# A change to a kernel

A Trainium2 kernel in raw Bass. Each change is traced through the code before it is run; then its result is given, and at the end why.

## The inputs

From the reference program:

~~~python
kernel_name = 'mk_gps_d1_gnn_r8_1d8c5e'
~~~

The reference program's inputs, by name, type and shape:

~~~text
x: float32 [2500, 1024]
src: int32 [42500]
dst: int32 [42500]
edge_weight: float32 [42500]
L0_gnn_W: float32 [1024, 1024]
L0_mix_Wq: float32 [1024, 1024]
L0_mix_bq: float32 [1024]
L0_mix_Wk: float32 [1024, 1024]
L0_mix_bk: float32 [1024]
L0_mix_Wv: float32 [1024, 1024]
L0_mix_bv: float32 [1024]
L0_mix_weights: float32 [16, 64, 64]
L0_ffn_w_gate: float32 [512, 1024]
L0_ffn_w_up: float32 [512, 1024]
L0_ffn_w_down: float32 [1024, 512]
~~~

## The kernel

This version passes the check below. Parts that the changes do not touch are left out, as marked.

~~~python
import numpy as np
import concourse.bass as bass
from concourse import mybir
F32 = mybir.dt.float32
F32R = mybir.dt.float32r
BF16 = mybir.dt.bfloat16
I32 = mybir.dt.int32
U32 = mybir.dt.uint32
ALU = mybir.AluOpType
ACT = mybir.ActivationFunctionType
AX = mybir.AxisListType
P = 128
NODES = 2500
EDGES = 42500
D = 1024
KT = D // P
INNER = 512
HEADS = 16
HD = D // HEADS
ROWS = 125
TILES = NODES // ROWS
GT = 4
GN = GT * ROWS
GROUPS = TILES // GT
LN_EPS = 1e-5
QUANT_EPS = 1e-5
ROUND = 1.5 * 2.0 ** 23
A_PITCH = 2560
CH_BLOCK = 8
PAIRS = CH_BLOCK // 2
FULL = EDGES // P
TAIL = EDGES - FULL * P
BLOCKS = (EDGES + P * CH_BLOCK - 1) // (P * CH_BLOCK)
# ... lines 34 to 42 stand in the diff
G_RIGHT = [(2, 256, 768, 0, 0), (2, 768, EXT, 1, 0), (7, 896, EXT, 1, 258), (3, 384, 896, 2, 0), (3, 896, EXT, 3, 0),
           (6, 768, EXT, 3, 130), (4, None, 256, 4, 0), (4, 640, EXT, 5, 0), (5, 640, EXT, 6, 0)]
LEFT_WIDTHS = (512, 386, 512, 386)
RIGHT_WIDTHS = (512, 388, 512, 388, 256, 386, 386)
# ... lines 47 to 53 left out
NL, NR = len(LEFT_WIDTHS), len(RIGHT_WIDTHS)
NB = NL + NR
GEV = [sum(len(s) for s in (LEFT_SCALES + RIGHT_SCALES)[:n + 1]) for n in range(NB)]
# ... lines 57 to 62 left out
assert sum(EDGE_PLAN) == BLOCKS * PAIRS
SBUF_AT = 16640
SMALL_AT = SBUF_AT
KEYS_AT = SMALL_AT + 4096
W_AT = KEYS_AT + 5 * 4 * ROWS_C
# ... lines 68 to 73 stand in the diff
    eng.dma_start(dst[cut:ROWS], src[cut:ROWS]).then_inc(sem, 16)
def layer_kernel(nc, x, src, dst, edge_weight, W, Wq, bq, Wk, bk, Wv, bv, mix_w, w_gate, w_up, w_down, out):
    A = [nc.dram_tensor(f"A_dense{m}", (A_PITCH, A_PITCH), F32).ap() for m in range(2)]
    key_d = nc.dram_tensor("key_rows", (ROWS_C, P), F32).ap()
# ... lines 78 to 82 left out
    wT_d = nc.dram_tensor("ternary", (12, P, D), BF16).ap()
    cursor = {}
    def zone(label, at, end):
        cursor[label] = at
        def put(name, shape, dt=F32):
            size = 2 if dt == BF16 else 4
            here = cursor[label]
            cursor[label] = here + (int(np.prod(shape[1:])) * size + 31) // 32 * 32
            assert cursor[label] <= end, (name, cursor[label], end)
            return nc.alloc_sbuf_tensor_at(name, shape, dt, offset=here)
        return put
    small = zone("small", SMALL_AT, KEYS_AT)
# ... lines 95 to 98 left out
    neg_round = small("neg_round", [P, 1])
    bias = small("bias", [P, 2, KT, 2])
# ... lines 101 to 110 left out
    wq_sc = small("wq_sc", [P, 3, 4])
# ... lines 112 to 116 left out
    keys = zone("keys", KEYS_AT, W_AT)
# ... lines 118 to 122 left out
    cell = zone("cells", KEYS_AT + 2 * 4 * ROWS_C, W_AT)("cell", [P, ROWS_C], U32)
    late_keys = zone("late_keys", KEYS_AT + 4 * ROWS_C, W_AT)
    s_all = late_keys("s_all", [P, TILES, HEADS])
    Aside = zone("late_pair", KEYS_AT + 2 * 4 * ROWS_C, W_AT)("Aside", [P, 2, GN])
    assert cursor["late_keys"] <= KEYS_AT + 2 * 4 * ROWS_C
    wz = zone("W", W_AT, S_AT)
    WH = wz("WH", [P, KT, D], F32R)
    WL = wz("WL", [P, KT, D], F32R)
    raw = zone("W1", W_AT, S_AT)("raw", [P, 2 * KT, EXT])
    w1 = zone("W1r", W_AT + 6 * 4 * EXT + 16, S_AT)
    XT = w1("XT", [P, GT, KT, ROWS])
    ring = zone("W1n", W_AT + 10 * 4 * EXT + 16, S_AT)("ring", [P, 3, 2, EXT], F32R)
    brow = zone("W1b", W_AT + 60 * D, S_AT)("brow", [P, D])
    X = zone("S1", S_AT, E_AT)("X", [P, TILES, D])
    split = zone("S2", S_AT, E_AT)("split", [P, KT, 2, EXT], F32R)
    th = zone("S2t", S_AT, E_AT)
# ... lines 139 to 141 left out
    assert cursor["S2t"] >= S_AT + 2 * KT * 4 * EXT
    stage = th("stage", [P, 2, D])
    turned = th("turned", [P, D])
    S = zone("S3", S_AT, E_AT)("S", [P, TILES, D])
    e1 = zone("E1", E_AT, END_AT)
# ... lines 147 to 149 left out
    zeros = e1("zeros", [P, A_PITCH // 5])
    at = cursor["E1"]
    e1g = zone("E1g", at, END_AT)
# ... lines 153 to 155 left out
    e1k = zone("E1k", at, at + 4 * NB * 512)
# ... lines 157 to 160 left out
    bdqk = (bdq, zone("E1f", at, END_AT)("bdk", [P, KT, P]))
    ex = zone("E1x", at, END_AT)("ex", [P, 2, D])
    zx = zone("E2x", at, END_AT)("zx", [P, 2, D])
    e2 = zone("E2", cursor["E2x"], END_AT)
    xt = e2("xt", [P, 2, KT, ROWS])
    xtH, xtL = zip(*[[e2(f"xt{x}{i}", [P, KT, ROWS], F32R) for x in "HL"] for i in range(2)])
    e2s = zone("E2s", cursor["E2x"], cursor["E2x"] + 4 * 4 * KT * ROWS)
    SH0, SL0, SH1 = [e2s(f"{n}_first", [P, D], F32R) for n in ("SH0", "SL0", "SH1")]
# ... lines 169 to 178 stand in the diff
    SH = w3("SH", [P, 2, D], F32R)
    SL = w3("SL", [P, 2, D], F32R)
    zr = w3("zr", [P, GT, D])
    rc = w3("rc", [P, 2, D])
    e3 = zone("E3", E_AT, END_AT)
    Araw = e3("Araw", [P, 2, GN])
    AH = [e3(f"AH{i}", [P, GN], F32R) for i in range(2)]
# ... lines 186 to 191 stand in the diff
    rqT = s6("rqT", [P, 2, KT, P], BF16)
    gate = s6("gate", [P, 2, INNER])
    hid = s6("hid", [P, 2, INNER])
    hq16 = s6("hq16", [P, 2, INNER], BF16)
# ... lines 196 to 200 left out
        return PS[:, 2 * slot:2 * slot + 2, :].rearrange("p b n -> p (b n)")
    def by_block(ap):
        return ap.rearrange("p (k n) -> p k n", k=KT)
    def sem(name):
# ... lines 205 to 217 stand in the diff
    s_tr0 = sem("s_tr0")
    s_bias = sem("s_bias")
    s_c5 = sem("s_c5")
    s_const = sem("s_const")
# ... lines 222 to 224 left out
    s_fT = sems("s_fT", 2)
    s_fabs = sem("s_fabs")
    s_fb = sem("s_fb")
    s_fc = sem("s_fc")
    s_fill = sem("s_fill")
    s_flags = sem("s_flags")
    s_fm = sem("s_fm")
    s_fout = sems("s_fout", 2)
    s_fq16 = sems("s_fq16", 2)
# ... lines 234 to 239 stand in the diff
    s_h6 = sem("s_h6")
    s_hi5 = sems("s_hi5", 2)
    s_hq = sems("s_hq", 2)
# ... lines 243 to 250 left out
    s_pe5 = sems("s_pe5", 2)
# ... lines 252 to 312 left out
    def edge_pair(dve, pair, uses, block_slot, i):
# ... lines 314 to 316 left out
        for c in range(2):
            col = bass.ds(pair * 2 + c, 1)
            nc.vector.scalar_tensor_tensor(junk[:, slot, 2 * c:2 * c + 2, :].rearrange("p a n -> p (a n)"), row,
                                           key[:, col], wrow, ALU.is_equal, ALU.mult, accum_out=wtot[:, col])
        nc.vector.scalar_tensor_tensor(junk[:, slot, 4, :], row[:, 0:P], key[:, bass.ds(pair * 2, 1)],
                                       earlier[:, 1, :], ALU.is_equal, ALU.mult,
                                       accum_out=dup[:, bass.ds(pair * 2, 1)])
        nc.vector.scalar_tensor_tensor(junk[:, slot, 5:7, :].rearrange("p a n -> p (a n)"), row,
                                       key[:, bass.ds(pair * 2 + 1, 1)],
                                       earlier[:, :, :].rearrange("p a n -> p (a n)"), ALU.is_equal, ALU.mult,
                                       accum_out=dup[:, bass.ds(pair * 2 + 1, 1)]).then_inc(s_pair[slot], 1)
    def edge_flags(dve, b):
        for k in range(2):
            dve.wait_ge(s_pair[k], (b + 1) * (PAIRS // 2))
        cols = bass.ds(b * CH_BLOCK, CH_BLOCK)
        nc.vector.scalar_tensor_tensor(dup[:, cols], dup[:, cols], 1.0, away[:, cols], ALU.min, ALU.mult).then_inc(s_flags, 1)
        dve.wait_ge(s_flags, b * 2 + 1)
        nc.vector.tensor_tensor(cell[:, cols], dup[:, cols], key[:, cols], ALU.add).then_inc(s_flags, 1)
    def matrix_of(pair):
# ... lines 336 to 349 stand in the diff
        order_in, order_out = across_blocks(in_)
        return nc.vector.transpose(order_out(out_), order_in)
    def store_turned(eng, dram, rows, sem):
        for a in range(4):
            eng.dma_start(dram.rearrange("(b i) (a f) -> a i b f", b=4, a=4)[a],
                          rows[a * 32:(a + 1) * 32, :].rearrange("p (b f) -> p b f", b=4)).then_inc(sem, 16)
    def store_halves(eng, dram, rows, sem, down):
        for a in range(4):
            for c in range(2):
                if down:
                    to = dram.rearrange("(b i) (c a f) -> c a i b f", b=4, c=2, a=4)[c, a]
                else:
                    to = dram.rearrange("(b i) (a c f) -> c a i b f", b=4, c=2, a=4)[c, a]
                eng.dma_start(to, rows[a * 32:(a + 1) * 32, :].rearrange("p (b c f) -> p b c f", b=4, c=2)[:, :, c]).then_inc(sem, 16)
    def wait_stage4(eng):
        for i in range(2):
            eng.wait_ge(s_zx[i], ZX_END)
            eng.wait_ge(s_xt[i], 16 * 3 * HALF)
            eng.wait_ge(s_xth[i], 3 * HALF)
# ... lines 369 to 375 stand in the diff
    V_LOAD, V_TURN = KT, KT + 2
    def v_by_row(j):
        return v_rows[j].rearrange("p (a k j) -> p a k j", a=4, j=32)
    def v_columns(W_part, j):
        return W_part[:, :, j * P:(j + 1) * P].rearrange("p k (a j) -> p a k j", a=4)
    def bank_ready(eng, pos):
        if pos >= 8 + NB:
            eng.wait_ge(s_bs, pos - 8 - NB + 1)
        elif pos >= 8:
            eng.wait_ge(s_gev, GEV[pos - 8])
    def bank_done(eng, n, b):
        if b == (NR if n % 2 else NL) - 1:
            eng.wait_ge(s_gm, (TILES, G_ITEMS, G_ITEMS + KT, G_ITEMS + 2 * KT, G_ITEMS + 3 * KT, ITEMS)[n])
        else:
            eng.wait_ge(s_bank, n // 2 * (NB - 2) + (NL - 1 if n % 2 else 0) + b + 1)
    def load_key_rows(eng, b, slot):
        for buf, dram in ((keyrow, key_d), (ewrow, ew_d)):
            eng.dma_start(buf[:, slot, :], dram[bass.ds(b * CH_BLOCK, CH_BLOCK), :].rearrange("(o c) p -> o (c p)", o=1)
                         .to_broadcast([P, CH_BLOCK * P])).then_inc(s_row[slot], 16)
# ... lines 395 to 397 left out
    def _(sp):
# ... lines 399 to 421 left out
        def load_raw(n, arrived):
            m, j = divmod(n, KT)
# ... lines 424 to 430 left out
        for i in range(GT):
            sp.wait_ge(s_xTout[i], 16 * GROUPS)
        for n in range(6, 10):
            load_raw(n, s_raw[1])
        def next_key_rows(first, last):
            for b in range(sum(EDGE_PLAN[:first]) // PAIRS, sum(EDGE_PLAN[:last]) // PAIRS):
# ... lines 437 to 450 left out
        def load_tile(t, i):
            sp.dma_start(xt[:, i].rearrange("p k r -> p (k r)"),
                         xnT_d[bass.ds(t, 1)].rearrange("o p k r -> (o p) (k r)")).then_inc(s_xt[i], 16)
# ... lines 454 to 481 left out
            sp.wait_ge(s_red[i], PASS)
            load_v_rows(i)
        for t in range(TILES):
# ... lines 485 to 491 stand in the diff
        load_v_rows(7)
        sp.wait_ge(s_vl, KT - 1)
        sp.dma_start(bvb[:, :], bv.rearrange("(o n) -> o n", o=1).to_broadcast([P, D])).then_inc(s_wT, 16)
        sp.wait_ge(s_vl, KT)
# ... lines 496 to 502 stand in the diff
            else:
                rows = w_down[2 * a * P:2 * (a + 1) * P, :].rearrange("(b p) n -> p b n", p=P)
                sp.dma_start(fwb[:, n % 2, :].rearrange("p (b n) -> p b n", b=2), rows).then_inc(s_fw[n % 2], 16)
        for i in range(2):
            load_x(i, i)
            load_rows(i)
        def load_A(s, g, i):
            for buf, mat in ((Araw, A[0]), (Aside, A[1])):
                sp.dma_start(buf[:, i, :], mat[bass.ds(s * ROWS, P), bass.ds(g * GN, GN)]).then_inc(s_Ar[i], 16)
        def load_next_A(hh):
            for i in range(2):
# ... lines 514 to 520 stand in the diff
            sp.wait_ge(s_xtl[i], h + 2 * HALF + 1)
            if not isinstance(h, int) or t + 2 < TILES:
# ... lines 523 to 566 stand in the diff
            sp.wait_ge(s_lo5[i], GROUPS * HALF)
            sp.wait_ge(s_pe5[i], GROUPS * HALF)
        sp.wait_ge(s_rout, 32 * (GROUPS - 1))
        def load_r(t, i):
            split_rows(sp, rt[:, i, :], r_d[bass.ds(t * ROWS, ROWS), :], s_zx[i])
        for i in range(2):
            load_r(i, i)
        def write_rows(t, h, i):
            sp.wait_ge(s_z[i], HALF + h + 1)
            split_rows(sp, out[bass.ds(t * ROWS, ROWS), :], fin[:, i, :], s_uout[i])
        with sp.Fori(0, (TILES - GT) // 2 - 1) as h:
# ... lines 578 to 591 left out
    def _(pool):
        pool.memset(wst[:, :], 0.0).then_inc(s_fill, 1)
        pool.memset(ew[:, :], 0.0).then_inc(s_fill, 1)
        pool.memset(ident[:, :], 0.0).then_inc(s_const, 1)
        pool.memset(earlier[:, :, :], 1.0).then_inc(s_const, 1)
        pool.memset(eps[:, :], LN_EPS).then_inc(s_const, 1)
        pool.memset(neg_round[:, :], -ROUND).then_inc(s_const, 1)
        pool.wait_ge(s_const, 4)
        pool.affine_select(out=ident[:, :], in_=ident[:, :], compare_op=ALU.not_equal, fill=1.0, base=0,
                           pattern=[[-1, P]], channel_multiplier=1).then_inc(s_const, 1)
        pool.affine_select(out=earlier[:, 1, :], in_=earlier[:, 1, :], compare_op=ALU.is_gt, fill=0.0, base=0,
                           pattern=[[-1, P]], channel_multiplier=1).then_inc(s_const, 1)
        for t in (key, away):
            pool.iota(t[:, :], [[0, ROWS_C // 2], [1, 2]], base=A_PITCH - 2, channel_multiplier=A_PITCH,
                      allow_small_or_imprecise_dtypes=True).then_inc(s_fill, 1)
# ... lines 607 to 612 stand in the diff
            m = matrix_of(pair)
            if pair % PAIRS == 0:
                pool.wait_ge(s_flags, pair // PAIRS * 2 + 2)
            if turns[m]:
                for c in range(2):
                    pool.wait_ge(s_sc[m][c], turns[m] * 16)
            turns[m] += 1
            for col in range(2 * pair, min(2 * pair + 2, COLS)):
                c = col % 2
                pool.indirect_dma_start(cells[m], bass.IndirectOffsetOnAxis(cell[:, col:col + 1], 0),
                                        wtot[:, col:col + 1], None, compute_op=ALU.add).then_inc(s_sc[m][c], 16)
        pool.wait_ge(s_const, 8)
# ... lines 625 to 640 stand in the diff
            cols = slice(a, b)
            act.wait_ge(s_st, b)
            nc.scalar.activation(std[0:ROWS, cols], mv[0:ROWS, cols, 1], ACT.Sqrt, bias=eps[0:ROWS, :]).then_inc(s_std, 1)
        def high_of_rows(n):
# ... lines 645 to 661 left out
        act.wait_ge(s_const, 4)
# ... lines 663 to 666 left out
        for n in range(TILES):
# ... lines 668 to 684 left out
            if n == 5:
                act.wait_ge(s_tr0, 4)
                act.wait_ge(s_pad, 4)
                nc.scalar.activation(bias[:, :, :, 0], PS[:, 6, 0:2 * KT].rearrange("p (m j) -> p m j", m=2),
# ... lines 689 to 695 left out
            high_of_rows(n)
        def high_of_weights(m, j):
            n = m * KT + j
            act.wait_ge(s_raw[0 if n < 6 else 1 if n < 10 else 2], 32 + 16 * (4 if 6 <= n < 10 else 6))
# ... lines 700 to 709 stand in the diff
        nc.scalar.activation(raw[:, 0:KT, D:EXT], bias[:, 0], ACT.Copy).then_inc(s_ev0, 1)
        act.wait_ge(s_ev0, 5)
        act.wait_ge(s_lo, G_ITEMS)
        for j in range(2):
# ... lines 714 to 718 left out
        nc.scalar.activation(raw[:, KT:2 * KT, D:EXT], bias[:, 1], ACT.Copy).then_inc(s_ev0, 1)
# ... lines 720 to 728 left out
        def high_of_tile(i, m):
            act.wait_ge(s_xt[i], m * 16 + 16)
            act.wait_ge(s_mm[i], m)
            nc.scalar.activation(xtH[i][:, :, :], xt[:, i], ACT.Copy).then_inc(s_xth[i], 1)
        norm_of(1)
        for k in range(KT):
            act.wait_ge(s_fold, k + 1)
            nc.scalar.activation(TH[:, k, :], two_banks(1 + k % 3), ACT.Copy).then_inc(s_fh, 1)
            if k == 2:
                high_of_tile(0, 0)
# ... lines 739 to 742 left out
        for t in range(TILES):
            i = t % 2
            high_of_tile(1 - i, t // 2 + i)
# ... lines 746 to 750 left out
        def sources_out(h, i):
            act.wait_ge(s_mm[i], h + PASS + 1)
            nc.scalar.activation(S[0:ROWS, bass.ds(h * 2 + i, 1), :].rearrange("p o n -> p (o n)"),
                                 two_banks(i)[0:ROWS], ACT.Copy).then_inc(s_supev[i], 1)
        with act.Fori(0, HALF - 1) as h:
            for i in range(2):
                high_of_tile(1 - i, h + PASS + i)
# ... lines 758 to 761 left out
        def sums_of_weights(t):
            for a in range(2):
                act.wait_ge(s_fw[a], t * 16 + 16)
                nc.scalar.activation(fqb[:, a, :], fwb[:, a, :], ACT.Abs,
                                     accum_out=wabs[:, bass.ds(t * 2 + a, 1)]).then_inc(s_fabs, 1)
        high_of_tile(1, HALF - 1 + PASS)
# ... lines 768 to 770 left out
        sources_out(HALF - 1, 0)
        high_of_tile(0, HALF + PASS)
        sources_out(HALF - 1, 1)
# ... lines 774 to 793 stand in the diff
                sh = first_S[i][0][0:ROWS, :]
            act.wait_ge(s_pe5[i], m)
            nc.scalar.activation(sh, S[0:ROWS, bass.ds(s, 1), :].rearrange("p o n -> p (o n)"),
# ... lines 797 to 802 left out
        def deviation(g):
            act.wait_ge(s_rmv, g + 1)
            nc.scalar.activation(std[0:ROWS, 0:GT], group_mv[0:ROWS, :, 1], ACT.Sqrt, bias=eps[0:ROWS, :]).then_inc(s_std, 1)
        def integers(g, d):
            act.wait_ge(s_rq[d % 2], g * (GT // 2) + d // 2 + 1)
            nc.scalar.activation(rq16[0:ROWS, bass.ds(g * GT + d, 1), :].rearrange("p o n -> p (o n)"),
                                 rc[0:ROWS, d % 2, :], ACT.Identity, bias=neg_round[0:ROWS, :]).then_inc(s_rq16[d % 2], 1)
        act.wait_ge(s_mm[0], 3 * HALF)
# ... lines 811 to 818 stand in the diff
            high_of_pair(g, 0)
            high_of_pair(g, 1)
            deviation(g - 1)
# ... lines 822 to 830 left out
            with act.Fori(2 + GT, HALF) as h:
# ... lines 832 to 836 left out
        def silu_gate(t, i, m):
            act.wait_ge(s_acc[2 * i], GROUPS + m + 1)
            act.wait_ge(s_h[i], m)
            nc.scalar.activation(gate[0:ROWS, i, :], PS[0:ROWS, 2 * i, :], ACT.Silu,
                                 scale=g_back[0:ROWS, bass.ds(t, 1)]).then_inc(s_gate[i], 1)
        def ffn_tile(h, i):
            act.wait_ge(s_hq[i], h + 1)
            act.wait_ge(s_xtr[i], HALF + h)
            nc.scalar.activation(hq16[0:ROWS, i, :], hid[0:ROWS, i, :], ACT.Identity,
                                 bias=neg_round[0:ROWS, :]).then_inc(s_hq16[i], 1)
# ... lines 847 to 860 left out
        for t in range(TILES):
# ... lines 862 to 866 left out
            if t == 1:
                deviation(GROUPS - 1)
            if t in ROUNDED_AT:
                integers(GROUPS - 1, ROUNDED_AT.index(t))
    @block.vector
    def _(dve):
# ... lines 873 to 875 left out
        nc.vector.memset(bias[:, :, :, 1], 0.0).then_inc(s_pad, 1)
# ... lines 877 to 886 left out
        def normalise(a, b):
# ... lines 888 to 892 left out
            for t in range(a, b):
                nc.vector.tensor_scalar(X[0:ROWS, t, :], X[0:ROWS, t, :], mv[0:ROWS, t, 0:1], rstd[0:ROWS, t:t + 1],
                                        ALU.subtract, ALU.mult).then_inc(s_xn, 1)
# ... lines 896 to 899 left out
        def edge_keys():
            dve.wait_ge(s_fill, 4)
            dve.wait_ge(s_edges, 64)
            nc.vector.scalar_tensor_tensor(key[:, 0:FULL], iedge[:, 0, 0:FULL], float(A_PITCH), iedge[:, 1, 0:FULL],
                                           ALU.mult, ALU.add).then_inc(s_key, 1)
            nc.vector.scalar_tensor_tensor(key[0:TAIL, FULL:FULL + 1], iedge[0:TAIL, 0, FULL:FULL + 1], float(A_PITCH),
                                           iedge[0:TAIL, 1, FULL:FULL + 1], ALU.mult, ALU.add).then_inc(s_key, 1)
# ... lines 907 to 925 left out
        def edges(step):
            for pair in range(done[0], done[0] + EDGE_PLAN[step]):
                b, i = divmod(pair, PAIRS)
                if i == 0:
                    dve.wait_ge(s_row[b % 2], 32 * (b // 2 + 1))
                edge_pair(dve, pair, pair // 2, b % 2, i)
# ... lines 932 to 934 left out
        dve.wait_ge(s_const, 6)
# ... lines 936 to 942 left out
        def weigh(m, right):
            for b, n in enumerate(RIGHT_WIDTHS if right else LEFT_WIDTHS):
                bank_done(dve, 2 + 2 * m + right, b)
                at = b + right * NL
                o = PS[:, ((1 + m) * NB + at) % 8, 0:n]
                nc.vector.scalar_tensor_tensor(o, o, 1.0, Gs[:, at, 0:n], ALU.mult, ALU.mult,
                                               accum_out=parts[:, m, at:at + 1]).then_inc(s_bs, 1)
# ... lines 950 to 954 left out
        def sum_of_parts(m):
            dve.wait_ge(s_bs, (m + 1) * NB)
            dve.wait_ge(s_rs, 2)
            nc.vector.tensor_reduce(norms[:, 0, m:m + 1], parts[:, m, :], AX.X, ALU.add).then_inc(s_norm, 1)
        def scaled_maps(m):
# ... lines 960 to 963 left out
            for half in (slice(0, KT // 2), slice(KT // 2, KT)):
                nc.vector.tensor_scalar(bdqk[m][:, half].rearrange("p k n -> p (k n)"),
                                        bd[:, half].rearrange("p k n -> p (k n)"),
                                        norms[:, 2, m:m + 1], None, ALU.mult).then_inc(s_bdq, 1)
            nc.vector.tensor_tensor(norms[:, 3, m:m + 1], total, norms[:, 2, m:m + 1], ALU.mult).then_inc(s_norm, 1)
            dve.wait_ge(s_norm, n + 5)
            nc.vector.tensor_tensor(norms[:, 3, m:m + 1], norms[:, 3, m:m + 1], norms[:, 2, m:m + 1],
                                    ALU.mult).then_inc(s_norm, 1)
# ... lines 972 to 976 left out
        for m in range(2):
            nc.vector.scalar_tensor_tensor(squares[:, m], bias[:, m, :, 0], float(NODES), bias[:, m, :, 0], ALU.mult, ALU.mult,
# ... lines 979 to 1001 left out
        nc.vector.tensor_scalar(norms[:, 5, :], norms[:, 4, :], HD ** -0.5, None, ALU.mult).then_inc(s_norm, 1)
        dve.wait_ge(s_norm, 14)
        nc.vector.tensor_tensor(norms[:, 6, 0:1], norms[:, 5, 0:1], norms[:, 5, 1:2], ALU.mult).then_inc(s_norm, 1)
        dve.wait_ge(s_norm, 15)
        dve.wait_ge(s_bb, 2)
        for t in range(TILES):
# ... lines 1008 to 1015 left out
            nc.vector.tensor_tensor(ex[0:ROWS, i, :], two_banks(i)[0:ROWS], bb[0:ROWS, :], ALU.add).then_inc(s_ta[i], 1)
            edges(STEP_T + t)
            dve.wait_ge(s_ex[i], t // 2 + 1)
            nc.vector.tensor_reduce(s_all[0:ROWS, t, :], ex[0:ROWS, i, :].rearrange("p (h n) -> p h n", h=HEADS), AX.X,
                                    ALU.add).then_inc(s_red[i], 1)
            j = t - V_TURN
            if 0 <= j < KT:
# ... lines 1023 to 1025 left out
                turn_blocks(turned[:, :], stage[:, j % 2, :]).then_inc(s_vtr, 1)
        for i in range(2):
            dve.wait_ge(s_red[i], PASS)
        nc.vector.tensor_scalar(s_all[0:ROWS], s_all[0:ROWS], norms[0:ROWS, 6, 0:1], None, ALU.mult).then_inc(s_rs, 1)
# ... lines 1030 to 1035 left out
                for j in range(KT // 2):
                    low_of_block(j)
            low_of_tile(1 - i, PASS + t // 2 + i)
            edges(STEP_W + t)
# ... lines 1040 to 1046 stand in the diff
        dve.wait_ge(s_wT, 16)
        def stage4_tile(h, i):
            t = h * 2 + i
            v = two_banks(i)[0:ROWS]
            v_heads = v.rearrange("p (h n) -> p h n", h=HEADS)
            dve.wait_ge(s_mm[i], h + 2 * HALF + 1)
            nc.vector.tensor_tensor(v, v, bvb[0:ROWS, :], ALU.add).then_inc(s_vc, 1)
            for step, sums in enumerate((s_all, rs_all)):
                dve.wait_ge(s_vc, t * 3 + 1 + step)
                nc.vector.tensor_tensor(v_heads, v_heads, sums[0:ROWS, bass.ds(t, 1), :].rearrange("p o n -> p (o n)")[:, :, None]
                                        .to_broadcast([ROWS, HEADS, HD]), ALU.mult).then_inc(s_vc, 1)
            dve.wait_ge(s_vc, t * 3 + 3)
            dve.wait_ge(s_zx[i], h * 32 + 32)
            nc.vector.tensor_tensor(zx[0:ROWS, i, :], v, zx[0:ROWS, i, :], ALU.add).then_inc(s_z[i], 1)
        stage4_tile(0, 0)
        low_of_tile(0, 1 + 2 * HALF)
        stage4_tile(0, 1)
        for i in range(2):
            low_of_tile(1 - i, 1 + 2 * HALF + i)
            stage4_tile(1, i)
        low_of_tile(1, 2 + 2 * HALF)
        stage4_tile(2, 0)
        low_of_tile(0, 3 + 2 * HALF)
        dve.wait_ge(s_fabs, 12)
        nc.vector.tensor_reduce(wsum[:, :], wabs[:, :].rearrange("p (f a) -> p f a", f=3), AX.X, ALU.add).then_inc(s_fs, 1)
        stage4_tile(2, 1)
        dve.wait_ge(s_ftot, 1)
        nc.vector.tensor_scalar(wq_sc[:, :, 0], PS[:, 4, 0:3], 1.0 / (INNER * D), QUANT_EPS, ALU.mult, ALU.max).then_inc(s_fc, 1)
        dve.wait_ge(s_fc, 1)
# ... lines 1076 to 1095 stand in the diff
            dve.wait_ge(s_Ar[i], m * 32 + 32)
            nc.vector.tensor_tensor(Araw[0:ROWS, i, :], Araw[0:ROWS, i, :], Aside[0:ROWS, i, :], ALU.add).then_inc(s_Asum[i], 1)
            dve.wait_ge(s_s[i], m + 1)
            sh, sl = SH[0:ROWS, i, :], SL[0:ROWS, i, :]
            if isinstance(m, int) and m == 0:
                sh, sl = (b[0:ROWS, :] for b in first_S[i])
            nc.vector.tensor_tensor(sl, S[0:ROWS, bass.ds(s, 1), :].rearrange("p o n -> p (o n)"), sh.bitcast(F32), ALU.subtract)
            dve.wait_ge(s_hi5[i], m + 1)
            nc.vector.tensor_tensor(AL[i][0:ROWS, :], Araw[0:ROWS, i, :], AH[i][0:ROWS, :].bitcast(F32),
                                    ALU.subtract).then_inc(s_lo5[i], 1)
        def low_of_pair(g, h):
            for i in range(2):
                low_of_sources(h * 2 + i, i, g * HALF + h)
        def add_z(g):
            dve.wait_ge(s_zin, g * 32 + 32)
            for d in ORDER:
                if d != ORDER[-1]:
                    dve.wait_ge(s_acc[d], g + 1)
                else:
                    dve.wait_ge(s_pe5[1], g * HALF + HALF)
                nc.vector.tensor_tensor(zr[0:ROWS, d, :], two_banks(d)[0:ROWS], zr[0:ROWS, d, :], ALU.add).then_inc(s_r[d], 1)
# ... lines 1117 to 1121 left out
        def row_moments(g):
            dve.wait_ge(s_stc, 8 * GROUPS + g * 8 + 8)
# ... lines 1124 to 1134 left out
        def largest_r(g, d):
# ... lines 1136 to 1138 left out
            nc.vector.tensor_scalar(c, zr[0:ROWS, d, :], group_mv[0:ROWS, d, 0:1], rstd[0:ROWS, d:d + 1],
                                    ALU.subtract, ALU.mult).then_inc(s_c5, 1)
            dve.wait_ge(s_c5, g * GT + d + 1)
            nc.vector.tensor_reduce(f_sc[0:ROWS, d:d + 1], c, AX.X, ALU.max, apply_absolute_value=True).then_inc(s_f6, 1)
        def round_r(g, d):
            i, n = d % 2, (g * GT + d) * 4
            c, back = rc[0:ROWS, i, :], x_back[0:ROWS, bass.ds(g * GT + d, 1)]
            dve.wait_ge(s_f6, n + 1)
            nc.vector.tensor_scalar(back, f_sc[0:ROWS, d:d + 1], QUANT_EPS, 1.0 / 127.0, ALU.max, ALU.mult).then_inc(s_f6, 1)
# ... lines 1148 to 1150 left out
            dve.wait_ge(s_f6, n + 3)
            nc.vector.tensor_scalar(c, c, f_sc[0:ROWS, d:d + 1], 127.0, ALU.mult, ALU.min).then_inc(s_f6, 1)
            dve.wait_ge(s_f6, n + 4)
            nc.vector.tensor_scalar(c, c, -128.0, ROUND, ALU.max, ALU.add).then_inc(s_rq[i], 1)
# ... lines 1155 to 1162 stand in the diff
            low_of_sources(1, 1, g * HALF)
            row_stats(g - 1, ORDER[:2])
            low_of_sources(2, 0, g * HALF + 1)
            row_stats(g - 1, ORDER[2:])
            row_moments(g - 1)
            low_of_sources(3, 1, g * HALF + 1)
            inverse_deviation(g - 1)
            for d in range(GT):
                quantise_r(g - 1, d)
                low_of_pair(g, 2 + d)
            with dve.Fori(2 + GT, HALF) as h:
                low_of_pair(g, h)
        def scales_back(tiles):
            nc.vector.tensor_scalar(u_back[0:ROWS, tiles], x_back[0:ROWS, tiles], wq_sc[0:ROWS, 1, 2:3], None, ALU.mult)
            nc.vector.tensor_scalar(g_back[0:ROWS, tiles], x_back[0:ROWS, tiles], wq_sc[0:ROWS, 0, 2:3], None,
                                    ALU.mult).then_inc(s_fb, 1)
        def hidden(h, i, at=None):
            t = h * 2 + i
            sc, hh = h_sc[0:ROWS, i if at is None else at, :], hid[0:ROWS, i, :]
# ... lines 1182 to 1185 left out
            nc.vector.scalar_tensor_tensor(hh, PS[0:ROWS, 2 * i + 1, :], u_back[0:ROWS, bass.ds(t, 1)], gate[0:ROWS, i, :],
                                           ALU.mult, ALU.mult).then_inc(s_h[i], 1)
            dve.wait_ge(s_h[i], h + 1)
            nc.vector.tensor_reduce(sc[:, 0:1], hh, AX.X, ALU.max, apply_absolute_value=True).then_inc(s_h6, 1)
            dve.wait_ge(s_h6, n + 1)
            nc.vector.tensor_scalar(sc[:, 0:1], sc[:, 0:1], QUANT_EPS, 1.0 / 127.0, ALU.max, ALU.mult).then_inc(s_h6, 1)
            dve.wait_ge(s_h6, n + 2)
            nc.vector.reciprocal(sc[:, 1:2], sc[:, 0:1]).then_inc(s_h6, 1)
            nc.vector.tensor_tensor(sc[:, 2:3], sc[:, 0:1], wq_sc[0:ROWS, 2, 2:3], ALU.mult).then_inc(s_h6, 1)
            dve.wait_ge(s_h6, n + 4)
            nc.vector.tensor_scalar(hh, hh, sc[:, 1:2], 127.0, ALU.mult, ALU.min).then_inc(s_h6, 1)
            dve.wait_ge(s_h6, n + 5)
            nc.vector.tensor_scalar(hh, hh, -128.0, ROUND, ALU.max, ALU.add).then_inc(s_hq[i], 1)
        def add_down(t, bank=4):
            h, i = divmod(t, 2)
            at = i if t + 1 < TILES else 2
            dve.wait_ge(s_uout[i], h * 32)
            if t < TILES - GT:
                dve.wait_ge(s_zx[i], ZX_END + h * 32 + 32)
                rows = rt[0:ROWS, i, :]
            else:
                rows = zr[0:ROWS, t - (TILES - GT), :]
            if t + 1 < TILES:
                dve.wait_ge(s_u[i], h + 1)
                nc.vector.scalar_tensor_tensor(fin[0:ROWS, i, :], PS[0:ROWS, bank:bank + 2, :].rearrange("p b n -> p (b n)"),
                                               h_sc[0:ROWS, at, 2:3], rows, ALU.mult, ALU.add).then_inc(s_z[i], 1)
            else:
                for c in range(2):
                    cols = slice(c * 512, (c + 1) * 512)
                    dve.wait_ge(s_u[i], h + 1 + c)
                    nc.vector.scalar_tensor_tensor(fin[0:ROWS, i, cols], PS[0:ROWS, bank + c, :], h_sc[0:ROWS, at, 2:3],
                                                   rows[:, cols], ALU.mult, ALU.add).then_inc(s_z[i], 1)
        dve.wait_ge(s_rq[1], (TILES - GT) // 2)
        scales_back(slice(0, TILES - GT))
        add_z(GROUPS - 1)
        row_stats(GROUPS - 1, ORDER[:2])
        dve.wait_ge(s_fb, 1)
        hidden(0, 0)
        row_stats(GROUPS - 1, ORDER[2:])
        row_moments(GROUPS - 1)
        for t in range(1, TILES - GT - 2):
            hidden(t // 2, t % 2)
            add_down(t - 1)
            if t == 2:
                inverse_deviation(GROUPS - 1)
            if t + 1 in ROUNDED_AT:
                largest_r(GROUPS - 1, ROUNDED_AT.index(t + 1))
            if t in ROUNDED_AT:
                round_r(GROUPS - 1, ROUNDED_AT.index(t))
# ... lines 1235 to 1245 left out
    def _(pe):
        def transposes(slot, rows):
            for k in range(KT):
                last = nc.tensor.transpose(by_block(two_banks(slot))[:, k, :], rows[:, k * P:(k + 1) * P], ident[:, :])
            return last
        def gram(n, hi, lo, first, last_one):
# ... lines 1252 to 1254 left out
            for s, (i, a, b, bank, at) in enumerate(segments):
# ... lines 1256 to 1260 left out
                if a is None:
                    o = PS[:, (base + bank) % 8, at:at + 2 * P].rearrange("p (a n) -> p a n", a=2)
                    rh, rl = (v[:, 0:D].rearrange("p (a n) -> p a n", a=2)[:, :, 0:P] for v in (hi, lo))
                else:
                    o = PS[:, (base + bank) % 8, at:at + b - a]
# ... lines 1266 to 1272 left out
        pe.wait_ge(s_const, 6)
# ... lines 1274 to 1341 left out
        def map_of_bias():
            for j in range(KT):
                for m in range(2):
                    last = nc.tensor.matmul(by_block(two_banks(3))[:, j, :], bias[:, m, j, 0:1].to_broadcast([P, P]),
# ... lines 1346 to 1350 left out
        def tile_products(i, wh, wl, ready=None):
            for k in range(KT):
                if ready is not None:
# ... lines 1354 to 1366 left out
        with pe.Fori(1, HALF) as h:
# ... lines 1368 to 1381 left out
        with pe.Fori(1, HALF - 1) as h:
# ... lines 1383 to 1400 left out
        with pe.Fori(1, 3) as h:
# ... lines 1402 to 1407 left out
        pe.wait_ge(s_const, 7)
        with pe.Fori(3, HALF) as h:
# ... lines 1410 to 1414 left out
        pe.wait_ge(s_fc, 3)
        def sources(g, i, m, first, last_one, ends=False):
            pe.wait_ge(s_lo5[i], m + 1)
            sh, sl = SH[0:ROWS, i, :], SL[0:ROWS, i, :]
            if isinstance(m, int) and m == 0:
                sh, sl = (b[0:ROWS, :] for b in first_S[i])
            for d in ORDER:
# ... lines 1422 to 1425 left out
                rows = slice(d * ROWS, (d + 1) * ROWS)
                for c in range(2):
                    cols = slice(c * 512, (c + 1) * 512)
                    last = product3(PS[0:ROWS, 2 * d + c, :], AH[i][0:ROWS, rows], AL[i][0:ROWS, rows],
# ... lines 1430 to 1432 left out
                if ends and d == ORDER[2]:
                    for n in range(2):
                        pe.wait_ge(s_rq16[n], (TILES - GT) // 2)
                    pe.wait_ge(s_r[ORDER[0]], GROUPS)
                    rows_across(0, 0, X_BANK[0])
            last.then_inc(s_pe5[i], 1)
        def aggregate(g, ends=False):
            for i in range(2):
                sources(g, i, g * HALF, i == 0, False)
            with pe.Fori(1, HALF - 1) as h:
# ... lines 1443 to 1452 left out
        def rows_across(t, i, bank):
            for k in range(KT):
                last = nc.tensor.transpose(PS16[:, bank, k * P:k * P + ROWS],
                                           rq16[0:ROWS, bass.ds(t, 1), k * P:(k + 1) * P].rearrange("p o n -> p (o n)"),
# ... lines 1457 to 1459 left out
        with pe.Fori(1, GROUPS - 1) as g:
            aggregate(g)
        aggregate(GROUPS - 1, True)
# ... lines 1463 to 1466 left out
        def gate_up(i, m, hidden_of=None):
            pe.wait_ge(s_rqT[i], m + 1)
            pe.wait_ge(s_h[i], m)
            for c in range(2):
                for k in range(KT):
                    if hidden_of is not None and c == 1 and k == KT // 2:
# ... lines 1473 to 1505 left out
        pe.wait_ge(s_r[2], GROUPS)
# ... lines 1507 to 1509 left out
        for d in (1, 3):
            pe.wait_ge(s_r[d], GROUPS)
        ffn_tile(0, 0)
        ffn_tile(0, 1)
        with pe.Fori(1, (TILES - GT - 2) // 2) as h:
# ... lines 1515 to 1547 left out
~~~

## The check

Each version is built for the chip and then run in the instruction-level simulator with its race detector on. The run must end, and the outputs must be finite and agree with the reference within bounds. A version can fail by a data race, a semaphore race, a deadlock, NaN or inf, wrong values, a read of memory that it has not written, or a refusal by the build. The simulator fills memory that was never written with NaN and refuses most reads of bytes that still belong to an earlier tile.

## Change 1, to the kernel above

~~~diff
--- before.py
+++ after.py
@@ -34,9 +34,10 @@
 CHUNKS = BLOCKS * CH_BLOCK
 ROWS_C = CHUNKS
 CT = ROWS_C // 4
-ALONE = 12
+ALONE = 20
 COLS = FULL + 1
 NP = TILES // 2
+HALF = TILES // 2
 EXT = D + 2
 HALF_ROW = D // 2
 G_LEFT = [(0, 0, 512, 0, 0), (0, 640, EXT, 1, 0), (1, 128, 640, 2, 0), (1, 640, EXT, 3, 0)]
@@ -68,6 +69,8 @@
 S_AT = W_AT + 2 * 4 * KT * EXT + 32
 E_AT = S_AT + 4 * TILES * D
 END_AT = 229368
+CHUNKS_AT = (0, 1, 1, 1, 2, 1, 2, 1, 2, 1)
+assert len(CHUNKS_AT) == HALF and sum(CHUNKS_AT) == 12
 def split_rows(eng, dst, src, sem):
     cut = 112
     eng.dma_start(dst[0:cut], src[0:cut]).then_inc(sem, 16)
@@ -169,10 +172,9 @@
     e2b = zone("E2b", E_AT, END_AT)
     fwb = e2b("fwb", [P, 2, D])
     fqb = e2b("fqb", [P, 2, D], BF16)
-    fTb = e2b("fTb", [P, 2, D], BF16)
-    bvb = e2b("bvb", [P, D])
-    rs_all = e2b("rs_all", [P, TILES, HEADS])
-    assert cursor["E2b"] <= at
+    e2c = zone("E2c", E_AT + 16 * D, at)
+    bvb = e2c("bvb", [P, D])
+    rs_all = e2c("rs_all", [P, TILES, HEADS])
     row7 = zone("E2v", E_AT + 16 * D, END_AT)("row7", [P, D])
     w3 = zone("W3", W_AT, S_AT)
     wT = w3("wT", [P, 3, 4, D], BF16)
@@ -186,6 +188,10 @@
     AL = [e3(f"AL{i}", [P, GN], F32R) for i in range(2)]
     SL1 = zone("E3s", cursor["E3"], E_AT + 16 * D)("SL1_first", [P, D], F32R)
     first_S = ((SH0, SL0), (SH1, SL1))
+    e3w = zone("E3w", cursor["E3"] + 12 * 2 * D, cursor["E3"] + TILES * 2 * D)
+    gwb = e3w("gwb", [P, 2, D])
+    gqb = e3w("gqb", [P, 2, D], BF16)
+    gTb = e3w("gTb", [P, 2, D], BF16)
     rq16 = e3("rq16", [P, TILES, D], BF16)
     s6 = zone("S6", S_AT, E_AT)
     rt = s6("rt", [P, 2, D])
@@ -205,13 +211,11 @@
         return nc.alloc_semaphore(name)
     def sems(name, n=2):
         return [sem(f"{name}{i}") for i in range(n)]
-    HALF = TILES // 2
     PASS = HALF
     ZX_END = 32 * HALF
     s_Ar = sems("s_Ar", 2)
     s_Asum = sems("s_Asum", 2)
     s_Azero = sems("s_Azero", 2)
-    s_Bzero = sem("s_Bzero")
     s_acc = sems("s_acc", GT)
     s_bd = sem("s_bd")
     s_ev0 = sem("s_ev0")
@@ -234,6 +238,7 @@
     s_fr = sems("s_fr", 2)
     s_fs = sem("s_fs")
     s_ftot = sem("s_ftot")
+    s_gw = sems("s_gw", 2)
     s_fw = sems("s_fw", 2)
     s_gate = sems("s_gate", 2)
     s_h = sems("s_h", 2)
@@ -336,14 +341,6 @@
         return 0 if pair < ALONE else (pair + 1) % 2
     def columns_in(m, c):
         return sum(matrix_of(pair) == m and 2 * pair + c < COLS for pair in range(BLOCKS * PAIRS))
-    STRIPS = A_PITCH // P
-    def zero_strip(eng, m, r, sem):
-        eng.dma_start(A[m][r * P:(r + 1) * P, :].rearrange("p (r c) -> p r c", r=5),
-                      zeros[:, None, :].to_broadcast([P, 5, A_PITCH // 5])).then_inc(sem, 16)
-    def zeros_written(eng):
-        for i in range(2):
-            eng.wait_ge(s_Azero[i], 16 * STRIPS // 2)
-        eng.wait_ge(s_Bzero, 16 * STRIPS)
     def across_blocks(ap):
         return ap.rearrange("p (k b j) -> p b k j", b=4, j=32), lambda o: o.rearrange("p (b k j) -> p b k j", b=4, j=32)
     def turn_blocks(out_, in_):
@@ -369,7 +366,6 @@
             eng.wait_ge(s_xtl[i], 3 * HALF)
             eng.wait_ge(s_mm[i], 3 * HALF)
             eng.wait_ge(s_xout[i], 32 * HALF)
-            eng.wait_ge(s_fout[i], 128 * 6)
     v_rows = [zx[:, 0, :], zx[:, 1, :], keyrow[:, 0, :], keyrow[:, 1, :], ewrow[:, 0, :], ewrow[:, 1, :], row7[:, :],
               zx[:, 0, :]]
     v_in = [32 + 32] * 2 + [32 + 80] * 5 + [32 + 48]
@@ -485,7 +481,8 @@
             next_tile(TILES + t)
             next_key_rows(STEP_W + t, STEP_W + t + 1)
             if t == 17:
-                zeros_written(sp)
+                for i in range(2):
+                    sp.wait_ge(s_Azero[i], 16 * A_PITCH // P)
                 for j in range(2, 7):
                     load_v_rows(j)
         sp.wait_ge(s_vl, 2)
@@ -496,7 +493,7 @@
         def load_x(t, i):
             split_rows(sp, zx[:, i, :], x[bass.ds(t * ROWS, ROWS), :], s_zx[i])
         def load_rows(n):
-            f, a = divmod(n % 12, 4)
+            f, a = divmod(n, 4)
             if f < 2:
                 rows = (w_gate, w_up)[f][a * P:(a + 1) * P, :]
                 sp.dma_start(fwb[:, n % 2, :], rows).then_inc(s_fw[n % 2], 16)
@@ -514,7 +511,7 @@
                 sp.wait_ge(s_hi5[i], hh + 1)
                 sp.wait_ge(s_lo5[i], hh + 1)
                 load_A(((hh + 1) % HALF) * 2 + i, (hh + 1) // HALF, i)
-        def stage4_tile(h, i, chunk):
+        def stage4_tile(h, i):
             t = h * 2 + i
             nxt = (t + 2) % TILES
             sp.wait_ge(s_xth[i], h + 2 * HALF + 1)
@@ -523,44 +520,36 @@
                 load_tile(nxt, i)
             elif i:
                 load_next_A(0)
-            if chunk is None and isinstance(h, int) and t < 6:
+            if t < 5:
                 for a in range(2):
                     sp.wait_ge(s_fabs, 2 * t + a + 1)
                     load_rows(2 * t + a + 2)
-            if chunk is not None:
-                if chunk + 2 < 12:
-                    sp.wait_ge(s_fq16[i], chunk // 2 + 1)
-                    load_rows(12 + chunk + 2)
             sp.wait_ge(s_z[i], h + 1)
             split_rows(sp, z_d[bass.ds(t * ROWS, ROWS), :], zx[:, i, :], s_xout[i])
             if t + 2 < TILES:
                 sp.wait_ge(s_xout[i], h * 32 + 32)
                 load_x(nxt, i)
-            if chunk is not None:
-                sp.wait_ge(s_fT[i], chunk // 2 + 1)
-                store_halves(sp, wT_d[chunk], fTb[:, i, :], s_fout[i], chunk >= 8)
-        for h in range(3):
-            for i in range(2):
-                stage4_tile(h, i, None)
-        for h in range(3, 9):
-            for i in range(2):
-                stage4_tile(h, i, 2 * (h - 3) + i)
-        for i in range(2):
-            sp.wait_ge(s_fout[i], 128 * 6)
+        for h in range(9):
+            for i in range(2):
+                stage4_tile(h, i)
+        for i in range(2):
             for m in range(2):
                 sp.wait_ge(s_sc[m][i], 16 * columns_in(m, i))
         for i in range(2):
             load_A(i, 0, i)
-        for h in range(9, HALF):
-            for i in range(2):
-                stage4_tile(h, i, None)
+        for i in range(2):
+            stage4_tile(9, i)
         wait_stage4(sp)
         load_next_A(1)
         split_rows(sp, zr[:, :, :], z_d[0:GN, :].rearrange("(t r) d -> r t d", r=ROWS), s_zin)
+        for hh in range(2, HALF + 2):
+            load_next_A(hh)
         for f in range(3):
-            load_next_A(f + 2)
+            for i in range(2):
+                sp.wait_ge(s_fout[i], 128 * (2 * f + 2))
             sp.dma_start(wT[:, f], wT_d[4 * f:4 * f + 4].rearrange("c p n -> p c n")).then_inc(s_wT, 16)
-        with sp.Fori(5, GROUPS * HALF - 1) as hh:
+            load_next_A(HALF + 2 + f)
+        with sp.Fori(HALF + 5, GROUPS * HALF - 1) as hh:
             load_next_A(hh)
         for i in range(2):
             sp.wait_ge(s_hi5[i], GROUPS * HALF)
@@ -607,6 +596,13 @@
         pool.wait_ge(s_const, 6)
         pool.tensor_copy(ident16[:, :], ident[:, :]).then_inc(s_const, 1)
         pool.memset(zeros[:, :], 0.0).then_inc(s_const, 1)
+        STRIPS = A_PITCH // P
+        def zero_strip(m, r):
+            i = m * STRIPS + r
+            if i >= 2:
+                pool.wait_ge(s_Azero[i % 2], 16 * (i // 2))
+            pool.dma_start(A[m][r * P:(r + 1) * P, :].rearrange("p (r c) -> p r c", r=5),
+                           zeros[:, None, :].to_broadcast([P, 5, A_PITCH // 5])).then_inc(s_Azero[i % 2], 16)
         cells = [a.rearrange("a (b o) -> (a b) o", o=1) for a in A]
         turns = [0, 0]
         def scatter_pair(pair):
@@ -625,16 +621,33 @@
         for r in range(STRIPS):
             if r:
                 pool.wait_ge(s_gm, min(4 * r, TILES))
-            if r >= 2:
-                pool.wait_ge(s_Azero[r % 2], 16 * (r // 2))
-            zero_strip(pool, 0, r, s_Azero[r % 2])
+            zero_strip(0, r)
         for i in range(2):
             pool.wait_ge(s_Azero[i], 16 * (STRIPS // 2))
-        for pair in range(ALONE):
-            scatter_pair(pair)
-        pool.wait_ge(s_Bzero, 16 * STRIPS)
+        for r in range(STRIPS):
+            zero_strip(1, r)
+            scatter_pair(r)
+        for i in range(2):
+            pool.wait_ge(s_Azero[i], 16 * STRIPS)
         for pair in range(ALONE, (COLS + 1) // 2):
             scatter_pair(pair)
+        def load_chunk(c):
+            f, a = divmod(c, 4)
+            if f < 2:
+                rows = (w_gate, w_up)[f][a * P:(a + 1) * P, :]
+                pool.dma_start(gwb[:, c % 2, :], rows).then_inc(s_gw[c % 2], 16)
+            else:
+                rows = w_down[2 * a * P:2 * (a + 1) * P, :].rearrange("(b p) n -> p b n", p=P)
+                pool.dma_start(gwb[:, c % 2, :].rearrange("p (b n) -> p b n", b=2), rows).then_inc(s_gw[c % 2], 16)
+        wait_stage4(pool)
+        for c in range(2):
+            load_chunk(c)
+        for c in range(12):
+            if c + 2 < 12:
+                pool.wait_ge(s_fq16[c % 2], c // 2 + 1)
+                load_chunk(c + 2)
+            pool.wait_ge(s_fT[c % 2], c // 2 + 1)
+            store_halves(pool, wT_d[c], gTb[:, c % 2, :], s_fout[c % 2], c >= 8)
     @block.scalar
     def _(act):
         def deviations(a, b):
@@ -700,10 +713,6 @@
             if m:
                 act.wait_ge(s_gm, G_ITEMS + KT + j + 1)
             nc.scalar.activation(split[:, j, 0, :], raw[:, m * KT + j, :], ACT.Copy).then_inc(s_hi, 1)
-            if n == 0:
-                act.wait_ge(s_const, 8)
-            for r in range(n * STRIPS // (2 * KT), (n + 1) * STRIPS // (2 * KT)):
-                zero_strip(act, 1, r, s_Bzero)
         for i in range(GT):
             act.wait_ge(s_xTout[i], 16 * GROUPS)
         act.wait_ge(s_ev0, 4)
@@ -774,20 +783,17 @@
         high_of_tile(1, 2 * HALF)
         for j in range(KT // 2, KT):
             high_of_block(j)
+        high_of_tile(0, 1 + 2 * HALF)
         sums_of_weights(0)
-        high_of_tile(0, 1 + 2 * HALF)
+        high_of_tile(1, 1 + 2 * HALF)
         sums_of_weights(1)
         with act.Fori(1, 3) as h:
             for i in range(2):
-                high_of_tile(1 - i, h + 2 * HALF + i)
+                high_of_tile(i, h + 2 * HALF + 1)
                 sums_of_weights(h * 2 + i)
         with act.Fori(3, 9) as h:
             for i in range(2):
-                high_of_tile(1 - i, h + 2 * HALF + i)
-                act.wait_ge(s_fr[i], h - 2)
-                act.wait_ge(s_fT[i], h - 3)
-                nc.scalar.activation(fqb[:, i, :], fwb[:, i, :], ACT.Identity, bias=neg_round[:, :]).then_inc(s_fq16[i], 1)
-        high_of_tile(1, 9 + 2 * HALF)
+                high_of_tile(i, h + 2 * HALF + 1)
         def high_of_sources(s, i, m):
             sh = SH[0:ROWS, i, :]
             if isinstance(m, int) and m == 0:
@@ -811,8 +817,15 @@
         act.wait_ge(s_xtl[1], 3 * HALF)
         high_of_pair(0, 0)
         act.wait_ge(s_mm[1], 3 * HALF)
-        with act.Fori(1, HALF) as h:
+        chunk = 0
+        for h in range(1, HALF):
             high_of_pair(0, h)
+            for c in range(chunk, chunk + CHUNKS_AT[h]):
+                act.wait_ge(s_fr[c % 2], c // 2 + 1)
+                if c >= 2:
+                    act.wait_ge(s_fT[c % 2], c // 2)
+                nc.scalar.activation(gqb[:, c % 2, :], gwb[:, c % 2, :], ACT.Identity, bias=neg_round[:, :]).then_inc(s_fq16[c % 2], 1)
+            chunk += CHUNKS_AT[h]
         def move_rows(g):
             return bass.ds(g * GN, GN)
         with act.Fori(1, GROUPS) as g:
@@ -1040,7 +1053,8 @@
         low_of_tile(1, 2 * HALF)
         for j in range(KT // 2, KT):
             low_of_block(j)
-        zeros_written(dve)
+        for i in range(2):
+            dve.wait_ge(s_Azero[i], 16 * A_PITCH // P)
         dve.wait_ge(s_rs, 3)
         nc.vector.reciprocal(rs_all[0:ROWS], s_all[0:ROWS]).then_inc(s_rs, 1)
         dve.wait_ge(s_rs, 4)
@@ -1076,20 +1090,10 @@
         nc.vector.reciprocal(wq_sc[:, :, 1], wq_sc[:, :, 0]).then_inc(s_fc, 1)
         dve.wait_ge(s_fc, 2)
         nc.vector.reciprocal(wq_sc[:, :, 2], wq_sc[:, :, 1]).then_inc(s_fc, 1)
-        dve.wait_ge(s_fc, 3)
         with dve.Fori(3, 9) as h:
             for i in range(2):
                 low_of_tile(1 - i, h + 2 * HALF + i)
-                c = h * 2 + i - 6
-                dve.wait_ge(s_fw[i], (h - 3) * 16 + 7 * 16)
-                nc.vector.tensor_scalar(fwb[:, i, :], fwb[:, i, :], wq_sc[:, bass.ds(c // 4, 1), 1], 1.0,
-                                        ALU.mult, ALU.min).then_inc(s_fm, 1)
-                dve.wait_ge(s_fm, c + 1)
-                nc.vector.tensor_scalar(fwb[:, i, :], fwb[:, i, :], -1.0, ROUND, ALU.max, ALU.add).then_inc(s_fr[i], 1)
                 stage4_tile(h, i)
-                dve.wait_ge(s_fq16[i], h - 2)
-                dve.wait_ge(s_fout[i], (h - 3) * 128)
-                turn_blocks(fTb[:, i, :], fqb[:, i, :]).then_inc(s_fT[i], 1)
         low_of_tile(1, 9 + 2 * HALF)
         stage4_tile(9, 0)
         def low_of_sources(s, i, m):
@@ -1155,8 +1159,25 @@
         low_of_sources(0, 0, 0)
         low_of_sources(1, 1, 0)
         stage4_tile(9, 1)
-        with dve.Fori(1, HALF) as h:
-            low_of_pair(0, h)
+        dve.wait_ge(s_fc, 3)
+        chunk = 0
+        for h in range(1, HALF):
+            low_of_sources(2 * h, 0, h)
+            for c in range(chunk, chunk + CHUNKS_AT[h]):
+                i, f = c % 2, c // 4
+                dve.wait_ge(s_gw[i], c // 2 * 16 + 16)
+                nc.vector.tensor_scalar(gwb[:, i, :], gwb[:, i, :], wq_sc[:, f:f + 1, 1], 1.0,
+                                        ALU.mult, ALU.min).then_inc(s_fm, 1)
+                dve.wait_ge(s_fm, c + 1)
+                nc.vector.tensor_scalar(gwb[:, i, :], gwb[:, i, :], -1.0, ROUND, ALU.max, ALU.add).then_inc(s_fr[i], 1)
+            low_of_sources(2 * h + 1, 1, h)
+            for c in range(chunk, chunk + CHUNKS_AT[h]):
+                i = c % 2
+                dve.wait_ge(s_fq16[i], c // 2 + 1)
+                if c >= 2:
+                    dve.wait_ge(s_fout[i], c // 2 * 128)
+                turn_blocks(gTb[:, i, :], gqb[:, i, :]).then_inc(s_fT[i], 1)
+            chunk += CHUNKS_AT[h]
         with dve.Fori(1, GROUPS) as g:
             low_of_sources(0, 0, g * HALF)
             add_z(g - 1)
~~~

### Trace

1. Diff in order.
- `ALONE` 12→20; `HALF` moves to module level; `CHUNKS_AT` is added.
- `fTb` goes; `bvb`, `rs_all` move to zone `E2c` at `E_AT + 16*D`.
- New zone `E3w`: `gwb`, `gqb`, `gTb`, lying over `rq16`.
- `s_Bzero` goes, `s_gw` comes; the strip helpers leave; `wait_stage4` loses its `s_fout` line.
- SP: `s_Azero` waits, `load_rows` without modulus, `stage4_tile` without chunks, `wT` loads later.
- Pool: zeroes both matrices, then loads and stores the 12 weight chunks.
- ACT: no strips; tile order changed; quantising moves to group 0 of stage 5.
- DVE: `s_Azero` waits; chunk work moves to group 0.

2. `CHUNKS_AT` sums 0+1+1+1+2+1+2+1+2+1 = 12 over 10 entries, so both asserts hold.

3. Addresses. BLOCKS = 43523//1024 = 42, ROWS_C = 336. KEYS_AT = 20736, W_AT = 20736+6720 = 27456, S_AT = 27456+65664+32 = 93152, E_AT = 93152+81920 = 175072. END_AT − E_AT = 54296.

4. Does everything in E fit? `Araw` 4000, `AH` 2×2016, `AL` 2×2016: cursor E3 = E_AT+12064. `SL1` ends at 16160, within 16384. `rq16` takes 40960 and ends at 53024, within 54296. `E3w` runs from 12064+24576 = 36640 to 53024; `gwb` 8192 + `gqb` 4096 + `gTb` 4096 = 16384 fills it exactly. The build accepts the space. `bvb` + `rs_all` = 5376 from 16384 end at 21760, the same bytes as before, at or below `at`.

5. `s_Azero`: pool issues strips i = 0..39, each 16 on `i % 2`, so each semaphore ends at 20·16 = 320. SP and DVE wait 16·2560//128 = 320. Before strip i pool waits 16·(i//2), so only one increment per semaphore is in flight. Strip 20 waits 160, strip 39 waits 304. This closes. Pairs 0..19 are scattered only to A[0], whose strips were waited to 160 each; A[1] scatters follow the wait for 320.

6. Weight sums: SP loads n = 0, 1, then t = 0..4 loads 2t+a+2, up to 11. Each wait `s_fabs >= 2t+a+1` is met by `sums_of_weights(t)`, which needs `s_fw[a] >= 16t+16`. ACT's preceding `high_of_tile(i, h+2*HALF+1)` needs tile t+2, whose load SP issues ahead of the `s_fabs` wait. No cycle. DVE's 12 is reached. The last ACT call, h=8 i=1, is m=29, tile 19.

7. Chunk handshake: pool loads c=0,1; DVE scales and rounds, increments `s_fr[c%2]`; ACT converts, increments `s_fq16`; DVE turns, increments `s_fT`; pool stores in 8 DMAs = 128. For c=2 DVE waits `s_fout[0] >= 128`. SP waits 256, 512, 768, matching six chunks per parity. SP keeps loading A up to hh = 11 before the first of those waits, enough for group 0. No deadlock shows.

8. `gwb`, `gqb`, `gTb` share bytes with `rq16` tiles 12..19. Those tiles are written for group 3 much later, and SP's `s_fout` waits stand before `load_next_A(HALF + 2 + f)`, whose data ACT must see first. That overlap closes.

9. Who else owns bytes 36640..44832, where `gwb` lies? `zx` is at `at`, 8192 bytes; then `xt` 8000 and four 4000-byte tiles. These end within 54296, so b = cursor E2x ≤ 54296−24000 = 30296. Also at ≥ 21760 (the old assert `cursor["E2b"] <= at` passed), so b ≥ 29952. `E2s` starts at b: `SH0` b..b+4096, `SL0` b+4096..b+8192, `SH1` b+8192..b+12288. With b between 29952 and 30296, `SL0` ends at 38144 to 38488, past 36640; `SH1` starts there and ends at 42240 to 42584. So `gwb[:,0]` (36640..40736) covers the end of `SL0` and part of `SH1`; `gwb[:,1]` (40736..44832) covers the rest of `SH1`.

10. Are the first sources finished when pool loads `gwb`? The lines are `wait_stage4(pool)`, then `load_chunk(0)`, `load_chunk(1)`. `wait_stage4` waits `s_zx`, `s_xt`, `s_xth`, `s_xtl`, `s_mm`, `s_xout`. The last, `s_xout[1] >= 320`, needs `stage4_tile(9, 1)` on DVE, which stands after `low_of_sources(0, 0, 0)` and `low_of_sources(1, 1, 0)`. So the DVE write of `SL0` and its read of `SH1` come before the load. ACT's write of `SH1` is also before, through `s_s`.

11. And the PE reads? `sources` uses `sh, sl = (b[0:ROWS, :] for b in first_S[i])` for m = 0: i=0 reads `SL0`, i=1 reads `SH1`, over all columns. Completion is `last.then_inc(s_pe5[i], 1)`. Nothing in `wait_stage4`, nor earlier in pool, waits `s_pe5`. Can `s_xout` imply these reads? It depends on the DVE's final tile, which waits `s_mm[1]` = 30, an increment of stage 4, and on `s_lo5` producers, not on products of stage 5. Moreover the sources must write PSUM slot 1, which tile 19 occupies until DVE's add, so some of these reads naturally come after that tile. The Trainium skill's architecture page says engines are parallel and ordered only by semaphores. So the DMA into `gwb` and the PE read of `SH1` are unordered.

12. Could timing hide it? Four blocks of two halves with three products each for two sources is 48 matmuls of 512 columns, while the load needs a store and its own latency, about 2 µs each by the skill's DMA page. They are of similar length, and the race detector goes by order anyway. If bytes land early, values would be wrong too, but the race is met first.

13. Weighing: space, counts and handshakes hold; the new `gwb` load over `SL0`/`SH1`, still being read by PE for the first two sources, has no ordering wait on any schedule. The forecast is a data race in SBUF.

Verdict before the run: it fails with a data race (chance of passing: 5 in 100).

### Result

The version read memory that it had not written, or went out of bounds.

~~~text
RuntimeError: Attempt to read data for sbuf tensor SH1_first_114 (id: 71) accessed memory that's potentially conflicting with
  - gwb_131 (line 95, 
~~~

## Trying a fix

Steps 9 to 11 found this fault: `gwb_131` covers part of `SH1_first_114`, and no wait on `s_pe5` precedes `load_chunk(0)`. The printed message, cut after `(line 95, `, reports it as a refused read rather than a race. `SL0` needs the same protection, so pool must wait for both first sources.

~~~diff
--- before.py
+++ after.py
@@ -641,4 +641,6 @@
                 pool.dma_start(gwb[:, c % 2, :].rearrange("p (b n) -> p b n", b=2), rows).then_inc(s_gw[c % 2], 16)
         wait_stage4(pool)
+        for i in range(2):
+            pool.wait_ge(s_pe5[i], 1)
         for c in range(2):
             load_chunk(c)
~~~

Each `s_pe5[i]` reaches 1 on the last product that reads `SL0` or `SH1`, so the chunk loads come after both. The added wait closes no cycle: the DVE emits both first low parts and `stage4_tile(9, 1)` before it waits for `s_gw`, and ACT's first pair comes before its `s_fr` wait. Space and counts stay the same. The remaining risk is a second fault in the long chunk handshake or in left-out PE lines. Chance of passing: 83 in 100.

The patched version passed the check.

The pass confirms that waiting for both first sources on `s_pe5` suffices before pool loads `gwb`. With one hunk, it also shows that the wait closes no cycle here. It does not show whether i = 0 alone would fail, and the patched version was not run on a chip. `aggregate` issues source 0 before source 1 on PE, so a wait for `s_pe5[1]` alone should cover both sources; that was not run. The call of `aggregate` for group 0 stands in lines that are left out. The patch cures the fault. It gives up only the overlap of the first chunk loads with those products; `CHUNKS_AT` stands. No printed line shows another place to mend.

## Why change 1 failed

A wait orders the work whose completion it counts, and the work that is itself ordered before that, but nothing else. The waits of `wait_stage4` count stage 4, and none of them reports that PE has finished `sources` at m = 0. The message prints no reading instruction, but the reader is PE: the printed DVE read of `SH1` comes before the load, as step 10 found, and the patch adds nothing but a wait for PE's sources. `last.then_inc(s_pe5[i], 1)` sits on the last matmul of each source, and the Trainium skill's TensorE page says that matmuls complete in program order, so a count of 1 covers that source's reads.

Before the change the chunks used `fwb`, `fqb` and `fTb`, which end 16384 bytes past `E_AT`, below `SL0` and `SH1`. A chip run would be exposed too (not run): nothing orders the DMA after these reads, so it could replace source values under PE.

The trace in hindsight. Steps 9 to 11 reached the real cause with correct offsets, but steps 12 and 13 named the wrong outcome. Step 12 said "the race is met first". The stated check also "refuses most reads of bytes that still belong to an earlier tile". `gwb` and `SH1` are separately named tensors over the same bytes, so a load landing before the read can end in an ownership refusal, as it did here. Which of the two reports comes first was assumed.

Step 12's "similar length" rested on no measured time for the matmuls, so it could not tell which report would come first.

Step 8 placed `rq16` tiles 12 to 19 in group 3. With GT = 4, tiles 12 to 15 are group 3 and 16 to 19 are group 4. Its conclusion is unaffected.

The patched version keeps every offset and adds only the missing wait, so its pass agrees with the ordering fault of steps 10 and 11.

To carry over. When a new named buffer is laid over an older one and filled by DMA, check that the load is ordered after every engine's last access to the old name on the shared bytes, by a wait of its own or through work that is already ordered after that access. If that order is missing, this checker may report a byte-ownership refusal instead of a race.
